# A change to a kernel

A Trainium2 kernel in raw Bass. Each change is traced through the code before it is run; then its result is given, and at the end why.

## The inputs

From the reference program:

~~~python
kernel_name = 'mk_flamingo_gated_d4_seqx_r8_96be85'
~~~

The reference program's inputs, by name, type and shape:

~~~text
x: float32 [4, 256, 256]
ctx_1024: float32 [4, 256, 128]
g_xattn: float32 [4]
g_ffn: float32 [4]
L0_xattn_Wq: float32 [128, 128]
L0_xattn_bq: float32 [128]
L0_xattn_Wk: float32 [128, 128]
L0_xattn_bk: float32 [128]
L0_ffn_gate_w: float32 [64, 256]
L0_ffn_w_gate: float32 [64, 256, 128]
L0_ffn_w_up: float32 [64, 256, 128]
L0_ffn_w_down: float32 [64, 128, 256]
L1_xattn_in_proj_w: float32 [256, 128]
L1_xattn_conv_w: float32 [256, 4]
L1_xattn_conv_b: float32 [256]
L1_xattn_x_proj_w: float32 [40, 256]
L1_xattn_dt_proj_w: float32 [256, 8]
L1_xattn_dt_proj_b: float32 [256]
L1_xattn_A_log: float32 [256, 16]
L1_xattn_D: float32 [256]
L1_ffn_A: float32 [64, 16, 256]
L1_ffn_B: float32 [64, 256, 16]
L1_ffn_W: float32 [256, 256]
L1_ffn_bias: float32 [256]
L2_xattn_Wq: float32 [256, 2048]
L2_xattn_Wk: float32 [128, 2048]
L2_xattn_Wv: float32 [128, 2048]
L2_xattn_Wo: float32 [2048, 256]
L2_xattn_gq: float32 [128]
L2_xattn_gk: float32 [128]
L2_ffn_Wr: float32 [8, 256]
L2_ffn_Wg: float32 [8, 176, 256]
L2_ffn_Wu: float32 [8, 176, 256]
L2_ffn_Wd: float32 [8, 256, 176]
L2_ffn_Wsg: float32 [352, 256]
L2_ffn_Wsu: float32 [352, 256]
L2_ffn_Wsd: float32 [256, 352]
L3_xattn_in_proj_w: float32 [256, 128]
L3_xattn_conv_w: float32 [256, 1, 4]
L3_xattn_conv_b: float32 [256]
L3_xattn_x_proj_w: float32 [40, 256]
L3_xattn_dt_proj_w: float32 [256, 8]
L3_xattn_dt_proj_b: float32 [256]
L3_xattn_A_log: float32 [256, 16]
L3_xattn_D: float32 [256]
L3_ffn_gate_w: float32 [32, 256]
L3_ffn_Wg: float32 [32, 256, 96]
L3_ffn_Wu: float32 [32, 256, 96]
L3_ffn_Wd: float32 [32, 96, 256]
L3_ffn_cWg: float32 [16, 256, 128]
L3_ffn_cWu: float32 [16, 256, 128]
L3_ffn_cWd: float32 [16, 128, 256]
~~~

## The kernel

This version passes the check below. Parts that the changes do not touch are left out, as marked.

~~~python
from contextlib import ExitStack
import concourse.bass as bass
from concourse import mybir
F32 = mybir.dt.float32
BF16 = mybir.dt.bfloat16
I32 = mybir.dt.int32
U32 = mybir.dt.uint32
ALU = mybir.AluOpType
ACT = mybir.ActivationFunctionType
AX_X = mybir.AxisListType.X
ds = bass.ds
P = 128
# ... lines 13 to 41 left out
def flamingo_kernel(nc, A, out):
    with ExitStack() as ctx:
# ... lines 44 to 62 left out
        def area(at, *shape):
# ... lines 64 to 70 left out
            elif len(shape) == 3:
# ... lines 72 to 222 left out
        DI, DS, DR, DC = 256, 16, 8, 4
        HC = DI // P
        NB = 4
        GB = DS // NB
        GROUPS = B * GB * HC
# ... lines 228 to 328 left out
        def ssm_in_act(act, m):
            if m:
                act.wait_ge(s_ssm_sum, GROUPS)
# ... lines 332 to 341 left out
        def ssm_in_dve(dve, m):
            if m:
                dve.wait_ge(s_ssm_sum, GROUPS)
# ... lines 345 to 417 left out
        def ssm_dt_part(dve, m, c, part):
# ... lines 419 to 427 left out
            elif part == 2:
                dve_link(V.tensor_tensor(s, e, t, ALU.mult))
                dve_link(V.tensor_tensor(w, s, s, ALU.mult))
            elif part == 3:
                dve_link(V.tensor_scalar(t, w, c4, None, ALU.mult))
                horner(c3)
            elif part == 4:
                horner(c2)
                horner(c1)
            elif part == 5:
# ... lines 438 to 441 left out
        def ssm_load_sp(sp, m, b, g):
            n = m * B * GB + b * GB + g
            sp.wait_ge(s_ssm_in, HC * (n - 1))
            sp.wait_ge(s_ssm_hC, HC * (n - 1))
            if g == 0 and isinstance(b, int) and b == 0:
                sp.wait_ge(s_sp_bc, 16 * (m + 1))
                sp.wait_ge(s_sp_done, m + 1)
            for k in range(2):
                ssm_row_sp(sp, m, b, g, k)
# ... lines 451 to 454 left out
        def ssm_act(act, m, b, j):
            g, c = j // HC, j % HC
            q = m * GROUPS + b * GB * HC + j
            if j == 0 and isinstance(b, int) and b == 0:
                act.wait_ge(s_A, 1)
                act.wait_ge(s_sp_done, m + 1)
            if not (isinstance(b, int) and m == 0 and b == 0 and j < 2):
                act.wait_ge(s_ssm_h, q - 1)
                act.sem_inc(s_ssm_go, 1)
            for n in range(NB):
                last = nc.scalar.activation(ssm_decay[:, j % 2, n * S + 1:(n + 1) * S], ssm_delta[:, c, ds(b * S + 1, S - 1)],
                                            ACT.Exp, scale=ssm_A[:, m, c, NB * g + n:NB * g + n + 1])
            last.then_inc(s_ssm_decay, 1)
        def ssm_in_product(dve, m, b, j):
            g, c = j // HC, j % HC
            q = m * GROUPS + b * GB * HC + j
            turns = (m * B + b) * (GB // 2) + g // 2
            dve.wait_ge(s_ssm_B[g % 2], turns * 16 + 16)
            if not (isinstance(b, int) and m == 0 and b == 0 and j < 1):
                dve.wait_ge(s_ssm_h, q)
            nc.vector.tensor_tensor(ssm_in.rearrange("p (n l) -> p n l", n=NB),
                                    ssm_B[:, g % 2, :].rearrange("p (n l) -> p n l", n=NB),
                                    ssm_du[:, c, ds(b * S, S)].unsqueeze(1).to_broadcast([P, NB, S]),
                                    ALU.mult).then_inc(s_ssm_in, 1)
        def ssm_scan(dve, m, b, j):
            q = m * GROUPS + b * GB * HC + j
            dve.wait_ge(s_ssm_in, q + 1)
            dve.wait_ge(s_ssm_decay, q + 1)
            if not (isinstance(b, int) and m == 0 and b == 0 and j < 2):
                dve.wait_ge(s_ssm_hC, q - 1)
            nc.vector.tensor_tensor_scan(ssm_h[:, j % 2, :], ssm_decay[:, j % 2, :], ssm_in, 0.0,
                                         ALU.mult, ALU.add).then_inc(s_ssm_h, 1)
        def ssm_dve(dve, m, b, j, pool=False):
            ssm_in_product(dve, m, b, j)
            ssm_scan(dve, m, b, j)
# ... lines 490 to 493 left out
        def ssm_hC(eng, ops, m, b, j):
            g = j // HC
            q = m * GROUPS + b * GB * HC + j
            turns = (m * B + b) * (GB // 2) + g // 2
            eng.wait_ge(s_ssm_h, q + 1)
            eng.wait_ge(s_ssm_C[g % 2], turns * 16 + 16)
            if not (isinstance(b, int) and b == 0 and j < 2):
                eng.wait_ge((s_ssm_sum, s_ssm_red)[m], b * GB * HC + (j - 1))
            ops.tensor_tensor(ssm_hC_buf[:, j % 2, :], ssm_h[:, j % 2, :], ssm_C[:, g % 2, :], ALU.mult).then_inc(s_ssm_hC, 1)
        def ssm_pe(pe, m, b, j):
            g, c = j // HC, j % HC
            q = m * GROUPS + b * GB * HC + j
# ... lines 506 to 508 left out
            for n in range(NB):
                last = nc.tensor.matmul(bank[6 + c][:, 0:S], ident[:, :], ssm_hC_buf[:, j % 2, n * S:(n + 1) * S],
                                        start=(g == 0 and n == 0), stop=(g == GB - 1 and n == NB - 1))
            last.then_inc(s_ssm_sum, 1)
        def ssm_out_pool(pool, m, b, j):
            c = j % HC
            q = b * GB * HC + j
            ssm_hC(pool, nc.gpsimd, m, b, j)
            pool.wait_ge(s_ssm_hC, m * GROUPS + q + 1)
            add = nc.gpsimd.tensor_tensor
            both = ssm_hC_buf[:, j % 2, 0:2 * S]
            add(both, both, ssm_hC_buf[:, j % 2, 2 * S:4 * S], ALU.add).then_inc(s_ssm_half[0], 1)
            after(pool, s_ssm_half, q + 1)
            parts = ssm_hC_buf[:, j % 2, 0:S], ssm_hC_buf[:, j % 2, S:2 * S]
            acc = ssm_acc[:, c, :]
            if j < HC:
                after(pool, s_ssm_red_y, b * HC)
                add(acc, parts[0], parts[1], ALU.add).then_inc(s_ssm_red, 1)
            else:
                pool.wait_ge(s_ssm_red, q - 1)
                add(acc, acc, parts[0], ALU.add).then_inc(s_ssm_some[0], 1)
                after(pool, s_ssm_some, b * (GB - 1) * HC + (j - HC + 1))
                add(acc, acc, parts[1], ALU.add).then_inc(s_ssm_red, 1)
        def ssm_out_dve(dve, m, b):
            for c in range(HC):
                dve.wait_ge(s_ssm_red, b * GB * HC + (GB - 1) * HC + c + 1)
                row = ssm_y[:, m, ds(b, 1), c, :].rearrange("p a l -> p (a l)")
                nc.vector.tensor_tensor(row, row, ssm_acc[:, c, :], ALU.add).then_inc(s_ssm_red_y, 1)
        def ssm_sum_dve(dve, m, b):
            dve.wait_ge(s_ssm_sum, m * GROUPS + (b + 1) * GB * HC)
# ... lines 539 to 815 left out
        todo = [w for c in range(HC) for w in f0_work[c]] + [("group", q // TURN, q % TURN) for q in range(GROUPS)]
# ... lines 817 to 846 left out
        def f0_sp(sp):
# ... lines 848 to 874 left out
            for n in range(PAIRS):
# ... lines 876 to 889 left out
                for b, j in f0_groups[n]:
                    g = b * GB + j // HC + 2
                    if j % HC == HC - 1 and g < B * GB:
                        ssm_load_sp(sp, 0, g // GB, g % GB)
# ... lines 894 to 1000 left out
        def f0_act_eng(act):
# ... lines 1002 to 1042 left out
            for n in range(PAIRS):
# ... lines 1044 to 1050 left out
                for b, j in f0_groups[n]:
                    ssm_act(act, 0, b, j)
# ... lines 1053 to 1310 left out
            nc.gpsimd.memset(ones_col[:, :], 1.0).then_inc(s_ones, 1)
            pool.wait_ge(s_l1_ld, 16 * 6)
            pool.wait_ge(s_gate, 1)
            pool_link(nc.gpsimd.tensor_tensor(l1_bias[:, :], l1_bias[:, :], tanh_g[:, 1, 1:2].to_broadcast([P, D]), ALU.mult))
            pool.wait_ge(s_y, 4 * NT)
            nc.gpsimd.tensor_tensor(x[:, :, :], x[:, :, :], l1_bias[:, :].unsqueeze(1).to_broadcast([P, NT, D]),
                                    ALU.add).then_inc(s_ones, 1)
            for i in range(NT):
                pool.wait_ge(s_l1_v, i + 1)
                if i >= 2:
                    pool.wait_ge(s_l1_Pt, i - 1)
                if i < 2:
                    pool.wait_ge(s_l1_prep, len(l1_groups))
                nc.gpsimd.tensor_tensor(l1_P[:, i % 2, :].rearrange("p (a r) -> p a r", r=R1),
                                        l1_mask[:, i % 2, :].unsqueeze(2).to_broadcast([P, A1, R1]),
                                        l1_v[:, i % 2, :].unsqueeze(1).to_broadcast([P, A1, R1]),
                                        ALU.mult).then_inc(s_l1_P, 1)
        H, HB = 16, 4
        L2_SCALE_EPS = EPS * P
        at = l1_free + 2 * AR + K1 * A1
        x_wq = area(at, 2, HD * P); at += 2 * HD * P
        x_wk = area(at, 2, P); at += 2 * P
        x_wv = area(at, 2, P); at += 2 * P
        x_wo = area(at, 2, D); at += 2 * D
        x_wvT = area(at, P); at += P
        x_M = area(at, 2, D); at += 2 * D
        x_ctx = area(at, NT, C); at += NT * C
        x_kT = area(at, 2, T); at += 2 * T
        x_qT = area(at, 2, T); at += 2 * T
        x_qsq = area(at, T); at += T
        x_P = area(at, 2, TPB * S); at += 2 * TPB * S
        x_PT = area(at, 2, TPB * S); at += 2 * TPB * S
        x_OT = area(at, 2, S); at += 2 * S
        assert at <= SSM_AT, (at, SSM_AT)
        x_k = area(0, 2 * NT, P)
        x_ksq = area(2 * NT * P, NT, P)
        ssm_acc = area(3 * NT * P, HC, S)
        assert 3 * NT * P + HC * S <= l1_free + 2 * AR + K1 * A1
        x_gqk = sb("x_gqk", [P, 2])
        x_kss = sb("x_kss", [P, NT])
        x_kve = sb("x_kve", [P, NT])
        x_rk = sb("x_rk", [P, NT])
        x_qve = sb("x_qve", [P, NT])
        x_rq = sb("x_rq", [P, 2, NT])
        x_top = sb("x_top", [P, 2, TPB])
        x_nb = sb("x_nb", [P, 2, TPB])
        x_sum = sb("x_sum", [P, B, TPB])
        x_inv = sb("x_inv", [P, B, TPB])
        s_x_g = sem("s_x_g")
        s_x_gqk = sem("s_x_gqk")
        s_x_w = [sem(f"s_x_w{r}") for r in range(2)]
        s_x_wo_ld = sem("s_x_wo_ld")
        s_x_wk = [(s_f0_w[4 + r], 48 * PAIRS // WRING) for r in range(2)]
        s_x_vo = [(s_f0_w[6 + r], 48 * PAIRS // WRING) for r in range(2)]
        (s_x_K, s_x_Kc, s_x_ksq, s_x_kve, s_x_rk, s_x_khat, s_x_kt, s_x_kTc, s_x_q, s_x_qc, s_x_qsq, s_x_ss,
         s_x_qve, s_x_rq, s_x_S, s_x_top, s_x_max, s_x_exp, s_x_inv, s_x_M, s_x_Pt, s_x_PTc, s_x_O, s_x_Oc, s_x_wo,
         s_x_add) = (sem("s_x_" + n) for n in (
             "K Kc ksq kve rk khat kt kTc q qc qsq ss qve rq S top max exp inv M Pt PTc O Oc wo add").split())
        s_x_vT, s_x_vTc, s_x_Mc = (s_l0_energy, B), (s_l0_attT, B), (s_l0_attTp, B)
        s_ssm_half, s_ssm_some = (s_l0_out, B), (s_l0_att, B)
        def after(eng, sem_, value):
            if not (isinstance(value, int) and value <= 0):
                if isinstance(sem_, tuple):
# ... lines 1374 to 1381 stand in the diff
            sp.dma_start(x_gqk[:, 0:1], A["L2_xattn_gq"].rearrange("(p a) -> p a", a=1)).then_inc(s_x_g, 16)
            sp.dma_start(x_gqk[:, 1:2], A["L2_xattn_gk"].rearrange("(p a) -> p a", a=1)).then_inc(s_x_g, 16)
            wq = A["L2_xattn_Wq"].rearrange("(h p) n -> p h n", h=HD)
            sp.wait_ge(s_l1_prep, len(l1_groups))
            sp.wait_ge(s_f0_x, B)
            def load_k(g, r):
                sp.dma_start(x_wk[:, r, :], A["L2_xattn_Wk"][:, ds(g * P, P)]).then_inc(s_x_wk[r][0], 16)
            def load_q(g, r):
                sp.dma_start(x_wq[:, r, :].rearrange("p (h n) -> p h n", h=HD), wq[:, :, ds(g * P, P)]).then_inc(s_x_w[r], 16)
            def load_vo(g, r):
                sp.dma_start(x_wv[:, r, :], A["L2_xattn_Wv"][:, ds(g * P, P)]).then_inc(s_x_vo[r][0], 16)
                sp.dma_start(x_wo[:, r, :], A["L2_xattn_Wo"][ds(g * P, P), :]).then_inc(s_x_vo[r][0], 16)
            for g in range(2):
                load_k(g, g)
                load_q(g, g)
                load_vo(g, g)
            sp.wait_ge(s_x_K, 1)
            sp.dma_start(x_ctx, A["ctx_1024"].rearrange("b (h p) c -> p (b h) c", p=P)).then_inc(s_x_g, 16)
            def head(i, k):
                h = i * HB + k
                if beyond(h + 2):
                    return
                sp.wait_ge(s_x_K, 2 * h + 2)
                load_k(h + 2, k % 2)
                sp.wait_ge(s_x_q, 2 * h + 2)
                load_q(h + 2, k % 2)
                sp.wait_ge(s_x_M, h + 1)
                load_vo(h + 2, k % 2)
# ... lines 1410 to 1421 stand in the diff
                for p in range(2):
                    if p == 0:
                        after(pe, s_x_vTc, g)
                    else:
                        after(pe, s_x_Mc, g)
                    for t in range(4):
                        last = nc.tensor.matmul(bank[banks[p]][:, t * P:(t + 1) * P],
                                                ctxT[:, (4 * p + t) * P:(4 * p + t + 1) * P], x_wk[:, r, :], start=True, stop=True)
                    last.then_inc(s_x_K, 1)
            def queries(g, r, n, turns):
                if n == 0:
                    pe.wait_ge(s_x_w[r], turns * 16 + 16)
                    after(pe, s_x_qve, g)
                else:
                    pe.wait_ge(s_x_qc, 2 * g + 1)
                for c in range(HD):
                    last = nc.tensor.matmul(bank[2][:, :], x_wq[:, r, c * P:(c + 1) * P],
                                            yT[:, c, n * HALF:(n + 1) * HALF], start=(c == 0), stop=(c == HD - 1))
                last.then_inc(s_x_q, 1)
            def wv_turn(g, r, turns):
                after(pe, s_x_vo[r], turns * 32 + 32)
                after(pe, s_x_kTc, 2 * g - 1)
                nc.tensor.transpose(bank[0][:, 0:P], x_wv[:, r, :], ident[:, :]).then_inc(s_x_vT[0], 1)
            def wv_wo(g, r):
                after(pe, s_x_vTc, g + 1)
                after(pe, s_x_kTc, 2 * g)
                nc.tensor.matmul(bank[1][:, 0:D], x_wvT, x_wo[:, r, :], start=True, stop=True).then_inc(s_x_M, 1)
            def square_sums(g):
                pe.wait_ge(s_x_qsq, 2 * g + 2)
                for t in range(NT):
                    last = nc.tensor.matmul(bank[2][:, t:t + 1], x_qsq[:, t * P:(t + 1) * P], ones_col[:, :],
                                            start=True, stop=True)
                last.then_inc(s_x_ss, 1)
            def keys_turn(g, r):
                pe.wait_ge(s_x_khat, g + 1)
                for n in range(2):
                    if beyond(g + 1):
                        if n:
                            after(pe, s_x_Mc, g + 1)
                    else:
                        pe.wait_ge(s_x_Kc, 2 * (g + 1) + n + 1)
                    for t in range(4):
                        last = nc.tensor.transpose(bank[n][:, t * P:(t + 1) * P], x_k[:, NT * r + 4 * n + t, :], ident[:, :])
                    last.then_inc(s_x_kt, 1)
            def piece(i, k, b):
                h = i * HB + k
                r, turns = (k + 1) % 2, i * (HB // 2) + (k + 1) // 2
                if beyond(h + 1):
                    if b == 0:
                        pe.wait_ge(s_x_kTc, 2 * H)
                    if b < 3:
                        g_turn_pe(pe, b, (0, 1))
                    return
                if b == 0:
                    wv_turn(h + 1, r, turns)
                    queries(h + 1, r, 1, turns)
                elif b == 1:
                    square_sums(h + 1)
                    wv_wo(h + 1, r)
                elif b == 2:
                    if not beyond(h + 2):
                        keys(h + 2, k % 2, (0, 1), i * (HB // 2) + (k + 2) // 2)
                else:
                    keys_turn(h + 1, r)
                    if not beyond(h + 2):
                        queries(h + 2, k % 2, 0, i * (HB // 2) + (k + 2) // 2)
# ... lines 1488 to 1523 left out
            def step(i, k, b, ago=2):
                h = i * HB + k
                s = i * (HB * B) + (k * B + b)
# ... lines 1527 to 1542 left out
            for h in range(H):
                for b in range(B):
                    step(h // HB, h % HB, b, ago=min(h * B + b, 2))
            end = H * B
            turned(end - 1, B - 1)
            project_out(end - 2, H - 1, (H - 1) % 2, B - 2)
            mixed(end - 1, B - 1)
            project_out(end - 1, H - 1, (H - 1) % 2, B - 1)
        def x_act(act):
# ... lines 1552 to 1561 left out
                    last = nc.scalar.activation(x_ksq[:, t, :], x_k[:, NT * r + t, :], ACT.Square,
                                                accum_out=x_kss[:, t:t + 1])
                last.then_inc(s_x_ksq, 1)
            def queries_copy(g, r, n):
                act.wait_ge(s_x_q, 2 * g + n + 1)
                after(act, s_x_S, 4 * g - (4 if n else 6))
                nc.scalar.copy(x_qT[:, r, n * HALF:(n + 1) * HALF], bank[2][:, :]).then_inc(s_x_qc, 1)
                act.wait_ge(s_x_qc, 2 * g + n + 1)
                after(act, s_x_ss, g)
                nc.scalar.activation(x_qsq[:, n * HALF:(n + 1) * HALF], x_qT[:, r, n * HALF:(n + 1) * HALF],
                                     ACT.Square).then_inc(s_x_qsq, 1)
            def wv_copy(g):
                after(act, s_x_vT, g + 1)
                after(act, s_x_M, g)
                nc.scalar.copy(x_wvT, bank[0][:, 0:P]).then_inc(s_x_vTc[0], 1)
            def wv_wo_copy(g, r):
                act.wait_ge(s_x_M, g + 1)
                after(act, s_x_wo, 4 * g - 4)
                nc.scalar.activation(x_M[:, r, :], bank[1][:, 0:D], ACT.Copy,
                                     scale=tanh_g[:, 0, 2:3]).then_inc(s_x_Mc[0], 1)
            def keys_turn_copy(g, r):
                if isinstance(g, int) and g == 0:
                    act.wait_ge(s_x_gqk, 1)
                for n in range(2):
                    act.wait_ge(s_x_kt, 2 * g + n + 1)
                    after(act, s_x_S, 4 * g - 4)
                    nc.scalar.activation(x_kT[:, r, n * HALF:(n + 1) * HALF], bank[n][:, :], ACT.Copy,
                                         scale=x_gqk[:, 0:1]).then_inc(s_x_kTc, 1)
            def piece(i, k, b):
                h = i * HB + k
                r = (k + 1) % 2
                if beyond(h + 1):
                    if b < 3:
                        g_turn_act(act, b, (0, 1))
                    return
                if b == 0:
                    wv_copy(h + 1)
                    queries_copy(h + 1, r, 1)
                    if h >= 0 if isinstance(h, int) else True:
                        keys_squares(h + 1, r, 1)
                elif b == 1:
                    wv_wo_copy(h + 1, r)
                elif b == 2:
                    if not beyond(h + 2):
                        keys_copy(h + 2, k % 2, (0, 1))
                else:
                    keys_turn_copy(h + 1, r)
                    if not beyond(h + 2):
                        queries_copy(h + 2, k % 2, 0)
                        keys_squares(h + 2, k % 2, 0)
            def turned_copy(s, b):
                act.wait_ge(s_x_Pt, s + 1)
                after(act, s_x_O, s - 1)
                nc.scalar.copy(x_PT[:, b % 2, :], bank[6][:, :]).then_inc(s_x_PTc, 1)
            def step(i, k, b, first=False):
                s = i * (HB * B) + (k * B + b)
                if not first:
                    turned_copy(s - 1, (b - 1) % B)
                act.wait_ge(s_x_max, s + 1)
                after(act, s_x_Pt, s - 1)
                for t in range(TPB):
                    last = nc.scalar.activation(x_P[:, b % 2, t * S:(t + 1) * S], bank[4 + b % 2][:, t * S:(t + 1) * S], ACT.Exp,
                                                bias=x_nb[:, b % 2, t:t + 1], scale=x_rq[:, k % 2, TPB * b + t:TPB * b + t + 1],
                                                accum_out=x_sum[:, b, t:t + 1])
# ... lines 1626 to 1632 stand in the diff
            norm_act(act, 3)
            queries_copy(0, 0, 0)
            for b in range(B):
                piece(0, -1, b)
            for h in range(H):
                for b in range(B):
                    step(h // HB, h % HB, b, first=(h == 0 and b == 0))
            turned_copy(H * B - 1, B - 1)
        def x_dve(dve):
            V = nc.vector
            norm_dve(dve, 4)
            dve.wait_ge(s_x_g, 48)
            V.tensor_tensor(x_gqk[:, 0:1], x_gqk[:, 0:1], x_gqk[:, 1:2], ALU.mult).then_inc(s_x_gqk, 1)
            def krms(g):
                dve.wait_ge(s_x_ksq, 2 * g + 2)
                after(dve, s_x_rk, g)
                V.tensor_scalar(x_kve[:, :], x_kss[:, :], 1.0 / P, EPS, ALU.mult, ALU.add).then_inc(s_x_kve, 1)
            def qrms(g):
                dve.wait_ge(s_x_ss, g + 1)
                after(dve, s_x_rq, g)
                V.tensor_scalar(x_qve[:, :], bank[2][:, 0:NT], L2_SCALE_EPS, None, ALU.add).then_inc(s_x_qve, 1)
            def inverse(s, b):
                dve.wait_ge(s_x_exp, s + 1)
                V.reciprocal(x_inv[:, b, :], x_sum[:, b, :]).then_inc(s_x_inv, 1)
            def mixed_copy(s, b):
                dve.wait_ge(s_x_O, s + 1)
                after(dve, s_x_wo, s - 1)
                V.tensor_copy(x_OT[:, b % 2, :], bank[7][:, 0:S]).then_inc(s_x_Oc, 1)
            def add(s, b):
                dve.wait_ge(s_x_wo, s + 1)
                dve.wait_ge(s_x_inv, s + 1)
                after(dve, s_x_add, s)
                for t in range(TPB):
                    row = x[:, TPB * b + t, :]
                    last = V.scalar_tensor_tensor(out=row, in0=bank[3][:, t * D:(t + 1) * D], scalar=x_inv[:, b, t:t + 1], in1=row,
                                                  op0=ALU.mult, op1=ALU.add)
                last.then_inc(s_x_add, 1)
            def step(i, k, b, ago=2):
                h = i * HB + k
                s = i * (HB * B) + (k * B + b)
                par = b % 2
                if b == 0:
                    dve.wait_ge(s_x_rq, h + 1)
                dve.wait_ge(s_x_S, s + 1)
                after(dve, s_x_exp, s - 1)
                V.tensor_reduce(x_top[:, par, :], bank[4 + par][:, :].rearrange("p (t n) -> p t n", t=TPB), AX_X, ALU.max,
                                negate=True).then_inc(s_x_top, 1)
                dve.wait_ge(s_x_top, s + 1)
                for t in range(TPB):
                    last = V.tensor_scalar(x_nb[:, par, t:t + 1], x_top[:, par, t:t + 1],
                                           x_rq[:, k % 2, TPB * b + t:TPB * b + t + 1], None, ALU.mult)
                last.then_inc(s_x_max, 1)
# ... lines 1685 to 1701 stand in the diff
            late = [(1, part) for part in range(L1_PARTS - 7, 7)]
            for c, part in late[0:3]:
                ssm_dt_part(dve, 1, c, part)
            qrms(0)
            for c, part in late[3:]:
                ssm_dt_part(dve, 1, c, part)
            ssm_dt_done(dve)
            for h in range(H):
                for b in range(B):
                    step(h // HB, h % HB, b, ago=min(h * B + b, 2))
            end = H * B
            norm_stats(dve, range(0, TPB), s_x_add, end - 3)
            norm_stats(dve, range(TPB, 2 * TPB), s_x_add, end - 2)
            inverse(end - 1, B - 1)
            add(end - 2, B - 2)
            norm_stats(dve, range(2 * TPB, 3 * TPB), s_x_add, end - 1)
            mixed_copy(end - 1, B - 1)
            add(end - 1, B - 1)
            norm_stats(dve, range(3 * TPB, 4 * TPB), s_x_add, end)
        def x_pool(pool):
            def krms(g, r):
                pool.wait_ge(s_x_kve, g + 1)
                after(pool, s_x_khat, g)
                nc.gpsimd.tensor_tensor(x_rk[:, :], x_kve[:, :], minus_half[:, :], ALU.pow).then_inc(s_x_rk, 1)
                pool.wait_ge(s_x_rk, g + 1)
                rows = x_k[:, NT * r:NT * (r + 1), :]
                nc.gpsimd.tensor_tensor(rows, rows, x_rk[:, :].unsqueeze(2).to_broadcast([P, NT, P]),
                                        ALU.mult).then_inc(s_x_khat, 1)
            def qrms(g, r):
                pool.wait_ge(s_x_qve, g + 1)
                after(pool, s_x_exp, 4 * g - 4)
                nc.gpsimd.tensor_tensor(x_rq[:, r, :], x_qve[:, :], minus_half[:, :], ALU.pow).then_inc(s_x_rq, 1)
            def head(i, k, final=False):
                h = i * HB + k
# ... lines 1736 to 1742 stand in the diff
                head(h // HB, h % HB, final=(h == H - 1))
        E2, F2, FS2, K2 = 8, 176, 352, 2
        RC = E2 * F2 // P
        g_rows = [P] * RC + [min(P, FS2 - i * P) for i in range(-(-FS2 // P))]
        GC = len(g_rows)
        g_T = area(0, 3, 3 * D)
        g_raw = area(l1_free, 3, 3 * D)
        at = l1_free + 3 * 3 * D
        g_wbc = area(at, 3, T); at += 3 * T
        g_sg = area(at, 2, HALF); at += 2 * HALF
        g_m = area(at, HALF); at += HALF
        g_hT = area(at, 4, HALF); at += 4 * HALF
        assert 3 * 3 * D <= 3 * NT * P and at <= SSM_AT
        g_p = sb("g_p", [P, NT, E2])
        g_top = sb("g_top", [P, NT])
        g_sum = sb("g_sum", [P, NT])
        g_best = sb("g_best", [P, NT, 8])
        g_idx = sb("g_idx", [P, NT, 8], U32)
        g_idxf = sb("g_idxf", [P, NT, 8])
        g_eq = sb("g_eq", [P, NT, 2, E2])
        g_w = sb("g_w", [P, NT, E2])
        g_wT = ssm_y[0:E2, 0, :, :, :].rearrange(
            "p b c l -> p (b c l)")[:, 0:T]
        w_rows = nc.dram_tensor("w_rows", [E2, T], F32, kind="Internal").ap()
        def wait(eng, signal, value):
            eng.wait_ge(signal[0], signal[1] + value)
        s_g_pt = (s_l1_pt, len(l1_groups))
        s_g_prep = (s_l1_prep, len(l1_groups))
        s_g_logit = (s_l1_vec, NT)
        s_g_exp = (s_l1_mv, NT)
        s_g_top = (s_l1_sq, NT)
        s_g_w = (s_l1_v, NT)
        s_g_wt = (s_l1_Pt, NT)
        s_g_wT = (s_l1_PT, NT)
        s_g_rows = (s_x_g, 48)
        s_g_gu = (s_l1_P, NT)
        s_g_sg = (s_x_ksq, 2 * H)
        s_g_h = (s_x_Kc, 2 * H)
        s_g_d = (s_l1_out, NT)
        s_g_x = (s_l1_x, NT)
        s_g_raw = [(s_f0_w[r], 48 * PAIRS // WRING) for r in range(3)]
        s_g_bc = [(s_f0_w[3], 48 * PAIRS // WRING), (s_x_wo_ld, 0), (s_f0_w[4], 48 * PAIRS // WRING + 16 * H // 2)]
        g_spans = []
        for e in range(E2):
            f = e * F2
            while f < (e + 1) * F2:
                stop = min((f // P + 1) * P, (e + 1) * F2)
                g_spans.append((f // P, f % P, stop - f // P * P, e))
                f = stop
        SH = GC - RC
        g_order = list(range(RC, GC)) + list(range(RC))
        g_steps = [(n, k) for n in range(2) for k in range(SH)] + [(n, k) for k in range(SH, GC) for n in range(2)]
        STEPS = 2 * GC
        def g_spans_of(c):
            return [s[1:] for s in g_spans if s[0] == c]
        def g_raw_count(k):
            return sum(2 + max(1, len(g_spans_of(g_order[j]))) for j in range(k % 3, k + 1, 3))
        def g_bc_count(m):
            return sum(len(g_spans_of(j)) for j in range(m % 3, m + 1, 3))
        def g_turn_at(k):
            return k + 1 if k < 6 else 2 * k - 4
        def g_load_sp(sp, k):
            c, r = g_order[k], k % 3
            rows, loaded = g_rows[c], s_g_raw[r][0]
            raw = g_raw[:, r, :]
            for w, kind in enumerate("gu"):
                if c < RC:
                    src = A["L2_ffn_W" + kind].rearrange("e f d -> (e f) d")[c * P:(c + 1) * P, :]
                else:
                    src = A["L2_ffn_Ws" + kind][(c - RC) * P:(c - RC) * P + rows, :]
                sp.dma_start(raw[0:rows, w * D:(w + 1) * D], src).then_inc(loaded, 16)
            raw_d = raw[:, 2 * D:3 * D].rearrange("p (h f) -> p h f", h=HD)
            if c >= RC:
                src = A["L2_ffn_Wsd"].rearrange("(h p) f -> p h f", p=P)[:, :, (c - RC) * P:(c - RC) * P + rows]
                sp.dma_start(raw_d[:, :, 0:rows], src).then_inc(loaded, 16)
            for p0, p1, e in g_spans_of(c):
                f0 = c * P + p0 - e * F2
                src = A["L2_ffn_Wd"].rearrange("e (h p) f -> p h e f", p=P)[:, :, e, f0:f0 + p1 - p0]
                sp.dma_start(raw_d[:, :, p0:p1], src).then_inc(loaded, 16)
        def g_turn_pe(pe, k, banks):
            r, rows = k % 3, g_rows[g_order[k]]
            wait(pe, s_g_raw[r], 16 * g_raw_count(k))
            if k:
                wait(pe, s_g_prep, k)
            for j in range(4):
                nc.tensor.transpose(bank[banks[0]][:, j * rows:(j + 1) * rows],
                                    g_raw[0:rows, r, j * P:(j + 1) * P], ident[0:rows, 0:rows])
            for j in range(HD):
                last = nc.tensor.transpose(bank[banks[1]][0:rows, j * P:(j + 1) * P],
                                           g_raw[:, r, 2 * D + j * P:2 * D + j * P + rows], ident[:, :])
            last.then_inc(s_g_pt[0], 1)
        def g_turn_act(act, k, banks):
            r, rows = k % 3, g_rows[g_order[k]]
# ... lines 1836 to 1842 stand in the diff
            share = 2 if t < 2 * SH else (2, 1, 1)[(t - 2 * SH) % 3]
            g_work[t], pending = pending[:share], pending[share:]
        assert not pending
        g_last = max(t for t in range(STEPS) if g_work[t])
        def g_group(q):
            return divmod(q, GB * HC)
        def g_sp(sp):
            for k in range(3, 6):
                wait(sp, s_g_pt, k - 2)
                g_load_sp(sp, k)
            scans = [q for t in range(STEPS) for what, q in g_work[t] if what == "product" and q % HC == 0]
            at = {q: t for t in range(STEPS) for what, q in g_work[t] if what == "product"}
            def scan_loads(t):
                while scans and at[scans[0]] <= t + 3:
                    b, j = g_group(scans.pop(0))
                    ssm_load_sp(sp, 1, b, j // HC)
            scan_loads(0)
            wait(sp, s_g_wT, 2)
            sp.dma_start(w_rows, g_wT[:, :]).then_inc(s_g_rows[0], 16)
            wait(sp, s_g_rows, 16)
            def rows_load(m):
                r = m % 3
                for p0, p1, e in g_spans_of(m):
                    sp.dma_start(g_wbc[p0:p1, r, :], w_rows[e:e + 1, :].to_broadcast([p1 - p0, T])
                                 ).then_inc(s_g_bc[r][0], 16)
            for m in range(3):
                rows_load(m)
            for t in range(SH, STEPS):
                for k in range(6, GC):
                    if g_turn_at(k - 3) == t:
                        wait(sp, s_g_pt, k - 2)
                        g_load_sp(sp, k)
                m, odd = divmod(t - 2 * SH - 2, 2)
                if m >= 0 and not odd and m + 3 < RC:
# ... lines 1877 to 1883 stand in the diff
            logits = pair_logits(bank[6], E2, g_wrT)
            norm_pe(pe, 5, 4, logits)
            logits.last.then_inc(s_g_logit[0], 1)
            def gate_up(t):
                n, k = g_steps[t]
                rows = g_rows[g_order[k]]
                wait(pe, s_g_prep, max(k + 1, *(j + 1 for j in range(GC) if j < SH or g_turn_at(j) <= t - 2)))
                if t >= 2:
                    wait(pe, s_g_h, t - 1)
                for w in range(2):
                    for h in range(HD):
                        at = (2 * w + h) * rows
                        last = nc.tensor.matmul(bank[2 * (t % 2) + w][0:rows, :], g_T[:, k % 3, at:at + rows],
                                                yT[:, h, n * HALF:(n + 1) * HALF], start=(h == 0), stop=(h == HD - 1))
                last.then_inc(s_g_gu[0], 1)
            def down(t):
                n, k = g_steps[t]
                rows = g_rows[g_order[k]]
                wait(pe, s_g_h, t + 1)
                for i in range(NT // 2):
                    last = nc.tensor.matmul(bank[4 + 2 * n + i // 2][:, i % 2 * D:(i % 2 + 1) * D],
                                            g_hT[0:rows, t % 4, i * P:(i + 1) * P], g_T[0:rows, k % 3, 2 * D:3 * D],
                                            start=(k == 0 and i % 2 == 0), stop=(k == GC - 1),
                                            skip_group_check=True)
                last.then_inc(s_g_d[0], 1)
            gate_up(0)
            for t in range(STEPS):
                if t + 1 < STEPS:
                    gate_up(t + 1)
                for k in range(SH, GC):
                    if g_turn_at(k) == t:
                        wait(pe, s_g_h, t + 1)
                        g_turn_pe(pe, k, (2 * (t % 2), 2 * (t % 2) + 1))
                if t == SH:
                    wait(pe, s_g_wT, 2)
                down(t)
                if t == SH - 1:
                    wait(pe, s_g_w, 1)
                    for q in range(2):
                        for i in range(4):
                            last = nc.tensor.transpose(bank[6 + q][0:E2, i * P:(i + 1) * P], g_w[:, 4 * q + i, :], ident[:, :])
                    last.then_inc(s_g_wt[0], 1)
        def g_act(act):
            norm_act(act, 4)
            wait(act, s_g_top, 1)
            nc.scalar.activation(g_p[:, :, :], g_p[:, :, :], ACT.Exp).then_inc(s_g_exp[0], 1)
            for t in range(STEPS):
                rows = g_rows[g_order[g_steps[t][1]]]
                wait(act, s_g_gu, t + 1)
                if t >= 2:
                    wait(act, s_g_h, t - 1)
                nc.scalar.activation(g_sg[0:rows, t % 2, :], bank[2 * (t % 2)][0:rows, :], ACT.Silu).then_inc(s_g_sg[0], 1)
                for k in range(SH, GC):
                    if g_turn_at(k) == t - 1:
                        g_turn_act(act, k, (2 * ((t - 1) % 2), 2 * ((t - 1) % 2) + 1))
                if t == SH:
                    wait(act, s_g_wt, 1)
                    for q in range(2):
                        nc.scalar.copy(g_wT[:, q * HALF:(q + 1) * HALF], bank[6 + q][0:E2, :]).then_inc(s_g_wT[0], 1)
                for what, q in (g_work[t + 1] if t + 1 < STEPS else []):
                    if what == "product":
                        ssm_act(act, 1, *g_group(q))
        def g_pool(pool):
            for q in range(XG, GROUPS):
                ssm_out_pool(pool, 1, *g_group(q))
        def g_dve(dve):
            V = nc.vector
            dve.wait_ge(s_x_add, H * B)
            norm_dve(dve, 5)
            wait(dve, s_g_logit, 1)
            logits = bank[6][:, 0:NT * E2].rearrange("p (i e) -> p i e", i=NT)
# ... lines 1955 to 1961 stand in the diff
            dve_link(V.tensor_tensor(g_p[:, :, :], g_p[:, :, :], g_sum[:, :].unsqueeze(2).to_broadcast([P, NT, E2]), ALU.mult))
            for i in range(NT):
                last = V.max(g_best[:, i, :], g_p[:, i, :])
            dve_link(last)
            for i in range(NT):
                last = V.max_index(g_idx[:, i, :], g_best[:, i, :], g_p[:, i, :])
            dve_link(last)
            dve_link(V.tensor_copy(g_idxf[:, :, :], g_idx[:, :, :]))
            for i in range(NT):
                last = V.tensor_tensor(g_eq[:, i, :, :], iota_e[:, 0:E2].unsqueeze(1).to_broadcast([P, K2, E2]),
                                       g_idxf[:, i, 0:K2].unsqueeze(2).to_broadcast([P, K2, E2]), ALU.is_equal)
            dve_link(last)
            dve_link(V.tensor_tensor(g_w[:, :, :], g_eq[:, :, 0, :], g_eq[:, :, 1, :], ALU.add))
            V.tensor_tensor(g_w[:, :, :], g_w[:, :, :], g_p[:, :, :], ALU.mult).then_inc(s_g_w[0], 1)
            def add(n):
                wait(dve, s_g_d, STEPS - 1 + n)
                for i in range(2):
                    rows = x[:, 4 * n + 2 * i:4 * n + 2 * i + 2, :].rearrange("p a n -> p (a n)")
                    V.scalar_tensor_tensor(out=rows, in0=bank[4 + 2 * n + i][:, :], scalar=tanh_g[:, 1, 2:3], in1=rows,
                                           op0=ALU.mult, op1=ALU.add).then_inc(s_g_x[0], 1)
                norm_stats(dve, range(4 * n, 4 * n + 4), s_g_x[0], s_g_x[1] + 2 * n + 2)
            for t in range(STEPS):
                n, k = g_steps[t]
                rows = g_rows[g_order[k]]
                wait(dve, s_g_sg, t + 1)
                if t >= 4:
                    wait(dve, s_g_d, t - 3)
                if t:
                    wait(dve, s_g_h, t)
                h = g_hT[0:rows, t % 4, :]
                if k < SH:
                    V.tensor_tensor(h, g_sg[0:rows, t % 2, :], bank[2 * (t % 2) + 1][0:rows, :], ALU.mult).then_inc(s_g_h[0], 1)
                else:
                    m = k - SH
                    if n == 0:
                        wait(dve, s_g_bc[m % 3], 16 * g_bc_count(m))
                    dve_link(V.tensor_tensor(g_m, g_sg[:, t % 2, :], bank[2 * (t % 2) + 1][:, :], ALU.mult))
                    V.tensor_tensor(h, g_m, g_wbc[:, m % 3, n * HALF:(n + 1) * HALF], ALU.mult).then_inc(s_g_h[0], 1)
                for what, q in g_work[t]:
                    if what == "product":
                        ssm_in_product(dve, 1, *g_group(q))
                    else:
                        ssm_scan(dve, 1, *g_group(q))
                    b, j = g_group(q)
                    if what == "scan" and j == HC - 1 and b > g_group(XG)[0]:
                        ssm_out_dve(dve, 1, b - 1)
                if t == g_last + 2:
                    ssm_out_dve(dve, 1, B - 1)
            add(0)
            add(1)
        E3, F3, K3, GROUP3 = 32, 96, 4, 2
        E3S, F3S, SMALL = E3 // GROUP3, 128, 0.05
        TILES = T * K3 // P + E3
        RUN = (T * K3 - E3) // P + E3
        assert TILES == E0 and F3S == P and RUN < TILES
        at = 0
        e_w = arena[:, at:at + E3 * HD * 2 * F3].rearrange(
            "p (e h n) -> p e h n", e=E3, h=HD); at += E3 * HD * 2 * F3
        e_cw = arena[:, at:at + E3S * HD * 2 * F3S].rearrange("p (e h n) -> p e h n", e=E3S, h=HD); at += E3S * HD * 2 * F3S
        e_wd = area(at, E3, D); at += E3 * D
        e_cwd = area(at, E3S, D); at += E3S * D
        assert at <= ARENA
        e_more = area(0, NT, D)
# ... lines 2025 to 2071 left out
        s_e_hTc = (s_x_O, H * B)
        s_e_st = [(sem(f"s_e_st{r}"), 0) for r in range(4)]
        s_e_ld = (s_x_w[0], 16 * H // 2)
# ... lines 2075 to 2468 left out
~~~

## The check

Each version is built for the chip and then run in the instruction-level simulator with its race detector on. The run must end, and the outputs must be finite and agree with the reference within bounds. A version can fail by a data race, a semaphore race, a deadlock, NaN or inf, wrong values, a read of memory that it has not written, or a refusal by the build. The simulator fills memory that was never written with NaN and refuses most reads of bytes that still belong to an earlier tile.

## Change 1, to the kernel above

~~~diff
--- before.py
+++ after.py
@@ -1374,8 +1374,11 @@
                     eng.wait_ge(sem_[0], sem_[1] + value)
                 else:
                     eng.wait_ge(sem_, value)
-        def x_group(h):
-            return divmod(h, GB * HC)
+        XG = GROUPS - 1
+        def x_main(h):
+            return divmod(2 * h, GB * HC)
+        def x_extra(h):
+            return divmod(2 * h - 1, GB * HC)
         def beyond(g):
             return isinstance(g, int) and g >= H
         def x_sp(sp):
@@ -1410,12 +1413,12 @@
             for g in range(3):
                 g_load_sp(sp, g)
             for h in range(H):
-                if h and h % HC == 0:
-                    b, j = x_group(h)
-                    ssm_load_sp(sp, 1, b, j // HC)
-                head(h // HB, h % HB)
                 if h == 0:
                     ssm_load_sp(sp, 1, 0, 0)
+                head(h // HB, h % HB)
+                if h + 1 < H:
+                    b, j = x_main(h + 1)
+                    ssm_load_sp(sp, 1, b, j // HC)
         def x_pe(pe):
             def keys(g, r, banks, turns):
                 after(pe, s_x_wk[r], turns * 16 + 16)
@@ -1626,7 +1629,9 @@
                 last.then_inc(s_x_exp, 1)
                 piece(i, k, b)
                 if b == 1:
-                    ssm_act(act, 1, *x_group(i * HB + k))
+                    ssm_act(act, 1, *x_main(i * HB + k))
+                if b == 3 and not beyond(i * HB + k + 1):
+                    ssm_act(act, 1, *x_extra(i * HB + k + 1))
             keys_copy(0, 0, (4, 5))
             keys_squares(0, 0, 0)
             keys_squares(0, 0, 1)
@@ -1685,17 +1690,19 @@
                 if ago >= 1:
                     inverse(s - 1, (b - 1) % B)
                 if b == 2:
-                    ssm_in_product(dve, 1, *x_group(h))
+                    ssm_in_product(dve, 1, *x_main(h))
                 elif b == 3:
-                    ssm_scan(dve, 1, *x_group(h))
+                    ssm_scan(dve, 1, *x_main(h))
+                elif h:
+                    (ssm_in_product, ssm_scan)[b](dve, 1, *x_extra(h))
                 if ago >= 2:
                     add(s - 2, (b - 2) % B)
                 if b == 1 and not beyond(h + 1):
                     krms(h + 1)
                 if b == 2 and not beyond(h + 1):
                     qrms(h + 1)
-                if b == 1 and h and x_group(h)[1] == 0:
-                    ssm_out_dve(dve, 1, x_group(h)[0] - 1)
+                if b == 0 and h >= 2 and x_extra(h - 1)[1] == GB * HC - 1:
+                    ssm_out_dve(dve, 1, x_extra(h - 1)[0])
                 if ago >= 1:
                     mixed_copy(s - 1, (b - 1) % B)
             krms(0)
@@ -1736,7 +1743,9 @@
                 if not final:
                     krms(h + 1, (k + 1) % 2)
                     qrms(h + 1, (k + 1) % 2)
-                ssm_out_pool(pool, 1, *x_group(h))
+                if h:
+                    ssm_out_pool(pool, 1, *x_extra(h))
+                ssm_out_pool(pool, 1, *x_main(h))
             krms(0, 0)
             qrms(0, 0)
             for h in range(H):
@@ -1836,7 +1845,6 @@
             wait(act, s_g_pt, k + 1)
             nc.scalar.copy(g_T[:, r, 0:4 * rows], bank[banks[0]][:, 0:4 * rows])
             nc.scalar.copy(g_T[0:rows, r, 2 * D:3 * D], bank[banks[1]][0:rows, 0:D]).then_inc(s_g_prep[0], 1)
-        XG = H
         g_work = [[] for t in range(STEPS)]
         pending = [(what, q) for q in range(XG, GROUPS) for what in ("product", "scan")]
         for t in range(1, STEPS):
@@ -1877,7 +1885,7 @@
                     wait(sp, s_g_h, 2 * SH + 2 * m + 2)
                     rows_load(m + 3)
                 scan_loads(t)
-                if t == g_last + 1:
+                if t == max(SH, g_last + 1):
                     e_early_sp(sp)
         def g_pe(pe):
             wait(pe, s_g_prep, 3)
@@ -1955,7 +1963,6 @@
             dve_link(V.tensor_reduce(g_top[:, :], logits, AX_X, ALU.max))
             V.tensor_tensor(g_p[:, :, :], logits, g_top[:, :].unsqueeze(2).to_broadcast([P, NT, E2]),
                             ALU.subtract).then_inc(s_g_top[0], 1)
-            ssm_out_dve(dve, 1, g_group(XG)[0] - 1)
             wait(dve, s_g_exp, 1)
             dve_link(V.tensor_reduce(g_sum[:, :], g_p[:, :, :], AX_X, ALU.add))
             dve_link(V.reciprocal(g_sum[:, :], g_sum[:, :]))
~~~

### Trace

1. The hunks, in order.
- `x_group` is replaced by `x_main(h)` = group 2h and `x_extra(h)` = group 2h-1, and `XG = GROUPS - 1`.
- - SP: the first `ssm_load_sp` moves in front of `head(0)`, and one load follows each head but the last (ssm_B, ssm_C, s_ssm_in, s_ssm_hC).
- ACT: `ssm_act` at b==1 for main and at b==3 for the next extra (ssm_decay).
- DVE: product and scan of extra at b==0 and b==1 (ssm_in, ssm_h); `ssm_out_dve` moves to b==0.
- Pool: `ssm_out_pool` of extra, then main (ssm_hC_buf, ssm_acc, s_ssm_red).
- `XG = H` is removed.
- `e_early_sp` fires at `max(SH, g_last + 1)`.
- g_dve loses one `ssm_out_dve`.

2. Coverage. B=4 follows from the x loops (`b` 0..3), GB=4 and HC=2, so GROUPS=32 and a batch has 8 groups. With H=16, main gives 0,2,..,30 and extra gives 1,3,..,29 for h=1..15. The `elif h:`, `if h:` and `not beyond(i * HB + k + 1)` guards drop group -1 and group 31. Group 31 is left for g, since XG=31. Every engine sees order 0,1,2,..: ACT has main(0), extra(1), main(1); DVE at head h has extra(h) at b=0,1 and main(h) at b=2,3; Pool has extra, then main. Each `q` matches its counter.

3. SP loads. Are rows overwritten too early? Load gi=h+1 has n=16+h+1 and waits for s_ssm_in and s_ssm_hC at 2(n-1)=32+2h, meaning groups 0..2h-1 of m=1. The slot's previous user, gi=h-1, served groups 2h-2 and 2h-1. First: gi=0 waits for 30, the end of m=0's n=14. Middle: gi=5 after head(4) waits for 40, groups through 7. Last: gi=15 after head(14) waits for 60, groups through 27. The two `wait_ge` lines cover every case, and a slot has one load in flight.

4. Does moving the first load before `head(0)` hang? It waits for s_sp_done >= 2. The printed DVE code calls `ssm_dt_done(dve)` after `qrms(0)`; its body is left out. `qrms(0)` needs `square_sums(0)`, from the pieces at h=-1, which use weights g=0 and g=1 and the context. The DMAs of those weights are issued earlier in x_sp. `head(0)` loads only g=2, first read by `keys(2)` in the piece of step (0,2). So nothing before the wait needs `head(0)`.

5. Can a later load starve PE? `head(h+1)` follows load gi=h+1, which waits for hC of extra(h). Pool does that in head(h) after `krms(h+1)` and `qrms(h+1)`, fed by DVE steps (h,1) and (h,2). PE first needs head(h+1)'s weights for `keys(h+3)` at (h+1,2). DVE (h,2) does not need them, so there is no cycle.

6. DVE and ACT. Product q waits for s_ssm_h >= q, so ssm_in is free. Scan q waits for decay q+1 and hC q-1, so ssm_h's slot is free. ACT at (h,1) for group 2h waits for the scan of 2h-2, DVE (h-1,3). ACT at (h,3) for 2h+1 waits for the scan of 2h-1, DVE (h,1), whose decay came from ACT (h-1,3). Scan 2h-1 needs hC of 2h-3, done in Pool head(h-1) before its main group. First trip: at h=1, extra=1 needs its decay from ACT (0,3), which waits for s_ssm_h >= 32, m=0's total. The dependencies run backward in time. No printed line waits on s_ssm_go; its count per group is unchanged.

7. The tightest place is the batch change. Head 4: Pool runs extra(4)=7, then main(4)=8, j=0, b=1, which stops at `after(pool, s_ssm_red_y, b * HC)` for 2. DVE issues `ssm_out_dve(0)` where `x_extra(h - 1)[1] == 7`, so 2h-3 = 7 mod 8: h=5, 9, 13, batches 0, 1, 2. At (5,0) DVE first needs s_x_rq >= 6 (Pool `qrms(5)`, head 4, before the ssm work), and product 9, needing scan 8 at (4,3) and rows gi=4. `ssm_out_dve` then waits for s_ssm_red 7 and 8, reached by group 7. Could PE hold up DVE (5,0)? Its keys for head 5 need khat >= 6, from `krms(5)` in Pool head 4, also before the block. The stop is released at (5,0). The scan of 9 at (5,1) needs hC of 7, already done.

8. ssm_acc. Pool's overwrite at j=0 and j=1 of the next batch waits for both red_y increments, and DVE's read waits for s_ssm_red, so both directions are ordered. In g, `3 * 3 * D <= 3 * NT * P` keeps g_T below ssm_acc. ssm_hC_buf's slot waits for s_ssm_red at local q-1, with Pool adds chained by their own waits. The GPSIMD page of the Trainium skill warns that successive Pool instructions do not order the cores; `pool.wait_ge(s_ssm_hC, ...)` and the `after` lines supply those waits.

9. The g part. FS2=352 gives SH=3, RC=11, GC=14, STEPS=28. Pending is product 31 and scan 31; at t=1 the share is 2, so both land in `g_work[1]` and g_last=1. ACT makes decay 31 at t=0. `scans` needs even q and is empty; group 31's rows came with gi=15. Batch 2 was output at h=13, so the removed call has no work left. `ssm_out_dve(1, 3)` runs at t=3 and waits for group 31's Pool result. `b > g_group(XG)[0]` is never true, so no batch is output twice.

10. `e_early_sp`. Without the `max`, t=2 would miss `range(SH, STEPS)`; with it the call occurs once, at t=3. Formerly, 32 groups minus 16 gave 32 items, ending near t=22, so it came after nearly all g loads; now it precedes `g_load_sp` for k=6. Could it overwrite live ssm buffers or wait on late g work? Its body is left out. SP has passed `wait(sp, s_g_wT, 2)`, which ACT signals at t=3 of its loop. PE's `gate_up(3)` waits for s_g_h 2, so DVE h(1) is done, but scan 31 is not proved finished by that alone. The printed s_e_ld base, `16 * H // 2` on s_x_w[0], is the finished total of the x loads. If its waits cover the scans, DVE and Pool reach group 31 without SP's later loads: k=6's load is needed only later. No printed line shows a fault.

11. Operands. The ops keep engines, shapes and memories; only indices move. The Pool operands stay SBUF areas. `divmod` yields plain integers, so the isinstance guards behave. Unprinted uses of `x_group` cannot be judged; all printed uses were replaced.

12. Weighing. The riskiest printed new access is Pool's ssm_acc overwrite at group 8 against DVE's read at (5,0); the red_y wait closes it, with no cycle. The remaining doubt is the earlier `e_early_sp`, whose waits are unseen. The forecast is a pass.

Verdict before the run: it passes the check (chance of passing: 77 in 100).

### Result

The version passed the check. It also gave the right result on a Trainium2 chip.

## Why change 1 passed

A near version deadlocked:

~~~text
DeadlockException: Deadlock detected!
simulate(): machine quiescent with 16 timeline(s) still parked — deadlock:
  core 0 I-12223: parked on SemWait { wait: SyncWait { sync_type: semaphore, id: 213, ant_name: Some("s_x_w0"), wait_mode: sem_ge_imm, wait_value: Some(352), wait_reg: None }, receive_overhead_ns: 12 }
  core 0 I-1709: parked on SemWait { wait: SyncWait { sync_type: semaphore, id: 179, ant_name: Some("s_f0_T"), wait_mode: sem_ge_imm, wait_value: Some(33), wait_reg: None }, receive_overhead_ns: 8 }
[cut]
~~~

From that version to this one:

~~~diff
--- before.py
+++ after.py
@@ -1886,5 +1886,5 @@
                     rows_load(m + 3)
                 scan_loads(t)
-                if t == g_last + 1:
+                if t == max(SH, g_last + 1):
                     e_early_sp(sp)
         def g_pe(pe):
~~~

The easiest place to break is the single call of `e_early_sp(sp)`. The call sits inside `for t in range(SH, STEPS)`, and SH=3, STEPS=28. With `XG = GROUPS - 1` = 31, only the product and scan of group 31 remain; both fall in `g_work[1]`, so g_last=1. `if t == g_last + 1` then tests t == 2, which the loop never takes, so this call of `e_early_sp(sp)` is never made. `max(SH, g_last + 1)` gives 3, the loop's first trip, so the call happens once.

The near version differs only there. Its message shows an instruction parked on `s_x_w0` at 352. `s_e_ld = (s_x_w[0], 16 * H // 2)` has base 128, which the eight even `load_q` calls supply; 352 asks for 224 more, fourteen DMA increments of 16. That `e_early_sp` issues some of them is likely, its body being left out. The park on `s_f0_T` at 33 is not pinned by printed lines; likely it follows.

The kernel before the change also had `t == g_last + 1`. There `XG = H` left 32 items, g_last was 21, and 22 lay inside the loop.

The deciding rule comes from the code: a trigger tested inside a loop must equal a value the loop takes.

The trace in hindsight. The forecast was right. Step 10 decided it: "Without the `max`, t=2 would miss `range(SH, STEPS)`" is what the near version's run shows. Step 9 supplies g_last=1.

Step 10 has one understated phrase: "it came after nearly all g loads". At t=22, the last `rows_load` (m=7, loading 10) stands just above the call, and the last `g_load_sp` (k=13) was at t=16, so all of them came first.

Step 4 rested on the left-out `ssm_dt_done`, step 10 on the body of `e_early_sp`. The run settles the doubt about the call at t=3 for the simulator; the stated chip run gave the right result too.

To carry over. When a change shrinks a work list whose last index triggers a one-time call inside a loop, recompute that index and check that the loop's range still contains the trigger value.
